# A change to a kernel

A Trainium2 kernel in raw Bass. Each change is traced through the code before it is run; then its result is given, and at the end why.

## The inputs

From the reference program:

~~~python
kernel_name = 'mk_adaln_ffn_d1_seqx_r4_41c87e'
~~~

The reference program's inputs, by name, type and shape:

~~~text
x: float32 [8, 512, 256]
itok_BxS_0_999: int32 [8, 512]
itok_BxS_0_4: int32 [8, 512]
cond_512: float32 [8, 128]
cond_64: float32 [8, 64]
fside_Bx32_0: float32 [8, 32]
mask_BxS_ik0: int32 [8, 512]
L0_cond_pw_g: float32 [250, 256]
L0_cond_pw_b: float32 [250, 256]
L0_cond_cp_g: float32 [5, 256]
L0_cond_cp_b: float32 [5, 256]
L0_cond_tm_g: float32 [5, 256]
L0_cond_tm_b: float32 [5, 256]
L0_cond_ms_g: float32 [3, 256]
L0_cond_ms_b: float32 [3, 256]
L0_cond_mem_W1: float32 [128, 256]
L0_cond_mem_b1: float32 [256]
L0_cond_mem_W2: float32 [256, 256]
L0_cond_mem_b2: float32 [256]
L0_cond_mem_g: float32 [256]
L0_cond_mem_be: float32 [256]
L0_cond_noi_W1: float32 [64, 256]
L0_cond_noi_b1: float32 [256]
L0_cond_noi_W2: float32 [256, 256]
L0_cond_noi_b2: float32 [256]
L0_cond_noi_g: float32 [256]
L0_cond_noi_be: float32 [256]
L0_cond_res_W1: float32 [32, 256]
L0_cond_res_b1: float32 [256]
L0_cond_res_W2: float32 [256, 256]
L0_cond_res_b2: float32 [256]
L0_cond_res_g: float32 [256]
L0_cond_res_be: float32 [256]
L0_cond_int_W1: float32 [1536, 256]
L0_cond_int_b1: float32 [256]
L0_cond_int_W2: float32 [256, 256]
L0_cond_int_b2: float32 [256]
L0_cond_int_g: float32 [256]
L0_cond_int_be: float32 [256]
L0_cond_aw: float32 [6]
L0_ffn_gate_w: float32 [16, 256]
L0_ffn_w1: float32 [16, 128, 256]
L0_ffn_w3: float32 [16, 128, 256]
L0_ffn_w2: float32 [16, 256, 128]
L0_ffn_sw1: float32 [128, 256]
L0_ffn_sw3: float32 [128, 256]
L0_ffn_sw2: float32 [256, 128]
~~~

## The kernel

This version passes the check below. Parts that the changes do not touch are left out, as marked.

~~~python
from contextlib import ExitStack
import numpy as np
import concourse.bass as bass
from concourse import mybir
F32 = mybir.dt.float32
F32R = mybir.dt.float32r
BF16 = mybir.dt.bfloat16
I32 = mybir.dt.int32
ALU = mybir.AluOpType
ACT = mybir.ActivationFunctionType
AX = mybir.AxisListType
P = 128
NB, S, D = 8, 512, 256
T = NB * S
TJ = S // P
KT = D // P
NE, TOPK, HID = 16, 4, 128
# ... lines 18 to 22 left out
COL_W, COL_TOK = D, D + NE
NACC = 2
NBLK = 80
assert P >= NBLK >= T * TOPK // BROWS + NE - 1 and NBLK % NACC == 0
BIG = 3.0e38
SEL = 64
NC, NM = 5, 3
EW = KT * 2 * HID + D
NLATE = 6
C_ID, C_UP, C_CAP, C_SEL, C_TOK, C_END = 0, 128, 256, 272, 273, 277
# ... lines 33 to 37 left out
def build(nc, x, pw_ids, sel_ids, pw_tab, consts, aw, int_w1, int_w2, int_b1, norm_bc,
          tabs, tab_b, gate, mlp_in, mlp_w1, mlp_w2, mlp_b2, mlp_cols, experts, out):
    xlist = nc.dram_tensor("xlist", [NE * CAP + BROWS, ROW], F32, kind="Internal").ap()
    accs = [nc.dram_tensor(f"acc{a}", [T + BROWS, D], F32, kind="Internal").ap() for a in range(NACC)]
    x_b = x.rearrange("(b j p) d -> p b j d", j=TJ, p=P)
    out_b = out.rearrange("(b j p) d -> p b j d", j=TJ, p=P)
    acc_b = [a[0:T, :].rearrange("(b j p) d -> p b j d", j=TJ, p=P) for a in accs]
    acc_r = [a[0:T, :].rearrange("(b r) d -> b r d", b=NB) for a in accs]
    x_r = x.rearrange("(b r) d -> b r d", b=NB)
    with ExitStack() as whole:
        sems = {}
        def sem(name):
            sems[name] = whole.enter_context(nc.semaphore(name))
            return sems[name]
        def psum(name, shape):
            return whole.enter_context(nc.psum_tensor(name, shape, F32))
        def sb(name, shape, dt=F32):
            return whole.enter_context(nc.sbuf_tensor(name, shape, dt))
        wff_at = -(-nc.sbuf_base // 32) * 32
        wff = sb("wff", [P, NE, 2, EW], F32R)
        cst = sb("cst", [P, C_END])
# ... lines 59 to 66 left out
        g.x_b, g.x_r, g.out_b, g.out_flat, g.acc_b, g.acc_r = x_b, x_r, out_b, out, acc_b, acc_r
        g.accs, g.xlist, g.pw_ids, g.sel_ids, g.pw_tab, g.consts = accs, xlist, pw_ids, sel_ids, pw_tab, consts
        g.aw, g.int_w1, g.int_w2, g.int_b1, g.norm_bc, g.tabs = aw, int_w1, int_w2, int_b1, norm_bc, tabs
        g.tab_b, g.gate, g.mlp_in, g.mlp_w1, g.mlp_w2, g.mlp_b2 = tab_b, gate, mlp_in, mlp_w1, mlp_w2, mlp_b2
        g.mlp_cols, g.experts, g.wff, g.cst, g.base = mlp_cols, experts, wff, cst, base
# ... lines 72 to 75 left out
def tokens_block(nc, g, sem):
    wff, cst, base, ident, xs = g.wff, g.cst, g.base, g.ident, g.xs
    T0, T1, G0, G1, H0, H1, Y0, Y1 = g.banks
    tb, gb, hb, yb = [T0, T1], [G0, G1], [H0, H1], [Y0, Y1]
    with ExitStack() as ctx:
        def sb(name, shape, dt=F32):
            return ctx.enter_context(nc.sbuf_tensor(name, shape, dt))
        wsh = sb("wsh", [P, 2, EW], F32R)
        wint = sb("wint", [P, 2, 8, D], F32R)
        wout = sb("wout", [P, 2, KT, D], F32R)
        wgate = sb("wgate", [P, 2, KT, NE], F32R)
        tab = sb("tab", [SEL, 4, D], F32R)
# ... lines 88 to 108 left out
        ve1, ve2, ve3 = (sb(f"ve{i}", [P, TJ]) for i in (1, 2, 3))
        rs1, rs2, rs3 = (sb(f"rs{i}", [P, TJ]) for i in (1, 2, 3))
# ... lines 111 to 135 left out
        raw = sb_at("raw", [P, 6, KT, D])
        wm = sb_at("wm", [P, KT, D])
        rawtab = sb_at("rawtab", [SEL, 4, D])
        tabhi = sb_at("tabhi", [SEL, 4, D], F32R)
        m_b2 = sb_at("m_b2", [96, D])
        rawtb = sb_at("rawtb", [P, 3, KT, SEL])
        rawo = sb_at("rawo", [P, KT, D])
# ... lines 143 to 145 left out
        rawg = sb_at("rawg", [P, KT, NE])
# ... lines 147 to 166 left out
        s_c1, s_c2, s_c3, s_c4, s_c5 = (sem(f"setup_in{i}") for i in range(5))
        s_stage = [sem("stage_in0"), sem("stage_in1")]
        s_split_hi, s_split_lo = sem("expert_hi"), sem("expert_lo")
        s_nm1, s_nm2 = sem("shift1"), sem("shift2")
        s_bn1, s_mv1, s_ve1, s_rs1 = sem("bn1"), sem("mv1"), sem("ve1"), sem("rstd1")
# ... lines 172 to 174 left out
        s_xT, s_xhT, s_hhT, s_g = sem("x_turned"), sem("xhat_turned"), sem("hhat_turned"), sem("gains")
        s_xhi, s_xlo, s_xhc, s_hhc = sem("x_hi"), sem("x_lo"), sem("xhat_copied"), sem("hhat_copied")
        s_oh, s_prod, s_phi, s_plo = sem("onehot"), sem("product"), sem("product_hi"), sem("product_lo")
# ... lines 178 to 184 left out
        s_h, s_ss, s_sa, s_ahi, s_alo = sem("shared_h"), sem("shared_silu"), sem("shared_act"), sem("shared_hi"), sem("shared_lo")
        s_ys, s_ysh, s_acc, s_st = sem("shared_y"), sem("shared_out"), sem("sums_begun"), sem("shared_stored")
        s_k, s_pk, s_ak, s_ek = sem("dve_setup"), sem("pool_setup"), sem("act_setup"), sem("pe_setup")
# ... lines 188 to 194 left out
                eng.wait_ge(sem, value)
                held(eng)
        LATE = NE - NLATE
        front_mem = [gt[:].rearrange("p j c -> p (j c)"), hhT[:].rearrange("p k s -> p (k s)"),
# ... lines 199 to 205 stand in the diff
            for e in of:
                r = eng.value_load(padrow[0:1, e:e + 1], min_val=e * CAP, max_val=e * CAP + T)
                eng.dma_start(g.xlist[bass.ds(r, BROWS), :].rearrange("(p t) c -> p t c", t=BT), padtile).then_inc(s_pads, 16)
        def batches(eng, step):
            for n in (0, 1):
                step(n, n, n > 0, True, True)
            with eng.Fori(0, NB // 2 - 2) as m:
                for q in (2, 3):
                    step(2 * m + q, q % 2, True, True, True)
            for n in (NB - 2, NB - 1):
                step(n, n % 2, True, n < NB - 1, False)
        block = ctx.enter_context(nc.Block())
        @block.sync
        def _(sp):
            def load_front(n):
                held_wait(sp, s_xh, TJ * n)
                held_wait(sp, s_xT, KT * n)
                sp.dma_start(xt[:], g.x_b[:, bass.ds(n, 1), :, :].rearrange("p o j d -> p (o j) d")).then_inc(s_x, 16)
                held_wait(sp, s_oh, n)
                sp.dma_start(ids[:], g.sel_ids[:, bass.ds(n, 1), :].rearrange("p o s -> p (o s)")).then_inc(s_ids, 16)
            def load_pid(n, par):
                held_wait(sp, s_gt, 16 * TJ * (n - 1))
                sp.dma_start(pid[:, par, :], g.pw_ids[:, bass.ds(n, 1), :].rearrange("p o j -> p (o j)")).then_inc(s_pid[par], 16)
            def load_chunk(c, e, s):
                held_wait(sp, s_split_hi, c - 1)
                held_wait(sp, s_split_lo, c - 1)
                sp.dma_start(stage[:, s, :], g.experts[bass.ds(e, 1), :, :].rearrange("o p c -> p (o c)")).then_inc(s_stage[s], 16)
            def start_sums(n):
                sp.dma_start(g.acc_r[1][bass.ds(n, 1), :, :], g.x_r[bass.ds(n, 1), :, :]).then_inc(s_acc, 16)
# ... lines 235 to 260 stand in the diff
                sp.dma_start(g.accs[a][T:T + BROWS, :], g.x_flat[0:BROWS, :]).then_inc(s_acc, 16)
            def step(n, par, prev, front, ahead):
                start_sums(n)
                c = n + SETUP_EXPERTS + 1
                if front:
                    load_chunk(c, c - 1, (par + SETUP_EXPERTS + 1) % 2)
                if ahead:
                    load_front(n + 2)
                    load_pid(n + 2, par)
# ... lines 270 to 285 stand in the diff
        @block.gpsimd
        def _(pool):
            pool.memset(neghalf[:], -0.5).then_inc(s_pk, 1)
            pool.memset(ones_bf[:], 1.0).then_inc(s_pk, 1)
            def rstd(rs, ve, s_ve, s_rs, n):
                pool.wait_ge(s_ve, n + 1)
                pool.tensor_tensor(rs[:], ve[:], neghalf[:, 0:TJ], ALU.pow).then_inc(s_rs, 1)
# ... lines 293 to 299 left out
            def shift(n):
                pool.wait_ge(s_u1, n + 1)
                pool.tensor_tensor(gt[:, :, 0:D], gt[:, :, 0:D], gt[:, :, D:2 * D], ALU.add).then_inc(s_u2, 1)
# ... lines 303 to 312 left out
            pool.wait_ge(s_pk, 2)
            rstd(rs1, ve1, s_ve1, s_rs1, 0)
            shift(0)
# ... lines 316 to 323 stand in the diff
                    rstd(rs2, ve2, s_ve2, s_rs2, n + 1)
                if prev:
                    scatter(n - 1, 1 - par, 0, 5)
                if ahead:
                    rstd(rs1, ve1, s_ve1, s_rs1, n + 2)
                if prev:
                    scatter(n - 1, 1 - par, 5, 11)
                rstd(rs3, ve3, s_ve3, s_rs3, n)
                if ahead:
                    gathers(n + 2, par)
                if prev:
# ... lines 335 to 337 left out
            for p in (0, 1):
                pool.wait_ge(s_sc[p], 16 * TOPK * TJ * (NB // 2))
        @block.scalar
        def _(act):
            def x_hi(n, h):
                if n is not None:
                    act.wait_ge(s_xT, KT * n + h + 1)
                    wait_past(act, s_hid, KT * n)
                    act.activation(xs[:, 0, h, :], tb[h][:], ACT.Copy).then_inc(s_xhi, 1)
            def x_norm(n):
                act.wait_ge(s_nm1, n + 1)
                wait_past(act, s_xhT, KT * n)
                held(act)
                for j in range(TJ):
                    act.activation(xh[:, j, :], xt[:, j, :], ACT.Identity, bias=nm1[:, j:j + 1],
                                   scale=rs1[:, j:j + 1]).then_inc(s_xh, 1)
            def h_norm(n):
                act.wait_ge(s_nm2, n + 1)
                held(act)
                for j in range(TJ):
                    act.activation(gt[:, j, 0:D], gt[:, j, 0:D], ACT.Identity, bias=nm2[:, j:j + 1],
                                   scale=rs2[:, j:j + 1]).then_inc(s_hh, 1)
            def xh_copy(n, h):
                act.wait_ge(s_xhT, KT * n + h + 1)
                wait_past(act, s_plo, 6 * n)
                wait_past(act, s_gate, n - 1)
                act.activation(xhT[:, h, :], tb[h][:], ACT.Copy).then_inc(s_xhc, 1)
            def hh_copy(n, h):
                act.wait_ge(s_hhT, KT * n + h + 1)
                act.activation(hhT[:, h, :], tb[h][:], ACT.Copy).then_inc(s_hhc, 1)
            def p_hi(n, q):
                act.wait_ge(s_prod, 6 * n + q + 1)
                act.activation(xs[:, 0, kslot(q), :], pbuf[q], ACT.Copy).then_inc(s_phi, 1)
            def silu(n, h):
# ... lines 372 to 375 left out
                act.activation(ssp[:, 0, h, :], sact[:, h, :], ACT.Copy).then_inc(s_shi, 1)
            def c_hi(n, h):
                act.wait_ge(s_cT, KT * n + h + 1)
                wait_past(act, s_h, 2 * n)
                act.activation(csp[:, 0, h, :], tb[h][:], ACT.Copy).then_inc(s_chi, 1)
            def logits_copy(n):
                act.wait_ge(s_lgT, n + 1)
                act.activation(lgT, Y0[0:NE, :], ACT.Copy).then_inc(s_lgc, 1)
# ... lines 384 to 390 left out
            def shared_hi(n, after):
                act.wait_ge(s_sa, n + 1)
                act.wait_ge(s_y2, TJ * after + TJ)
                act.activation(ssp[:, 0, 0, :], sact[:, 1, :], ACT.Copy).then_inc(s_ahi, 1)
            def shared_out(n):
                for b in (0, 1):
# ... lines 397 to 399 left out
                    act.activation(ysh[:, 2 * b:2 * b + 2, :].rearrange("p j d -> p (j d)"), hb[b][:], ACT.Copy).then_inc(s_ysh, 1)
            def split_hi(c, dst, s):
                act.wait_ge(s_stage[s], 16 * (c // 2 + 1))
                act.activation(dst, stage[:, s, :], ACT.Copy).then_inc(s_split_hi, 1)
            def split_hi_n(n, par):
                s = (par + SETUP_EXPERTS + 1) % 2
                act.wait_ge(s_stage[s], 8 * (n + SETUP_EXPERTS + 1 - s) + 16)
                held(act)
                act.activation(wff[:, bass.ds(n + SETUP_EXPERTS, 1), 0, :].rearrange("p o c -> p (o c)"),
# ... lines 409 to 415 stand in the diff
                for h in range(KT):
# ... lines 417 to 449 stand in the diff
                if front:
                    for h in (0, 1):
                        xh_copy(n + 1, h)
                if prev:
                    exps(n - 1)
                silu(n, 0)
                if front:
                    h_norm(n + 1)
# ... lines 458 to 472 left out
                if prev:
                    shared_hi(n - 1, n)
                if front:
                    for q in (4, 5):
                        p_hi(n + 1, q)
                if ahead:
                    x_norm(n + 2)
                if prev:
                    shared_out(n - 1)
# ... lines 482 to 487 stand in the diff
            for e in (LATE, LATE + 1):
                split_hi(e + 1, wff[:, e, 0, :], (e + 1) % 2)
            act.wait_ge(s_late, 16 * len(late_stage))
            for e, src in enumerate(late_stage, LATE + 2):
                act.activation(wff[:, e, 0, :], src, ACT.Copy).then_inc(s_split_hi, 1)
            pads(act, range(NE // 2, NE))
        @block.tensor
        def _(pe):
# ... lines 496 to 499 left out
            def turn(h, src):
                for j in range(TJ):
                    mm = pe.transpose(tb[h][:, j * P:(j + 1) * P], src(j, h), ident)
                return mm
            def turn_x(n):
                pe.wait_ge(s_x, 16 * (n + 1))
                for h in (0, 1):
                    pe.wait_ge(s_xhc, KT * n + h + 1)
                    turn(h, lambda j, h: xt[:, j, h * P:(h + 1) * P]).then_inc(s_xT, 1)
            def turn_xh(n):
                pe.wait_ge(s_xh, TJ * (n + 1))
                for h in (0, 1):
                    wait_past(pe, s_hhc, KT * (n - 1) + h + 1)
                    turn(h, lambda j, h: xh[:, j, h * P:(h + 1) * P]).then_inc(s_xhT, 1)
# ... lines 514 to 527 left out
            def gains(n, q):
                table, h = (1, 1, 2, 2, 0, 0)[q], q % 2
                pe.wait_ge(s_oh, n + 1)
                wait_past(pe, s_prod, 6 * n + q - 1)
                pe.matmul(gb[q % 2][:], tab[:, table, h * P:(h + 1) * P], oh[:], start=True, stop=True).then_inc(s_g, 1)
# ... lines 533 to 547 left out
            def second(n):
# ... lines 549 to 551 left out
                for j in range(TJ):
# ... lines 553 to 556 left out
                    pe.matmul(o, ones[:], tab[:, 3, :], start=False, stop=True).then_inc(s_y2, 1)
# ... lines 558 to 588 left out
            def shared_second(n):
                pe.wait_ge(s_ahi, n + 1)
                pe.wait_ge(s_alo, n + 1)
                for b in (0, 1):
                    for j in (2 * b, 2 * b + 1):
# ... lines 594 to 614 stand in the diff
                for k in range(KT):
# ... lines 616 to 623 stand in the diff
                mm = pe.transpose(Y1[:, k * 96:(k + 1) * 96], m_b2[0:96, k * P:(k + 1) * P], ident[0:96, 0:96])
            mm.then_inc(s_ek, 1)
            turn_hh(0)
            for q in range(4, 6):
                gains(0, q)
            pe.wait_ge(s_k, K_MT)
            for h in range(KT):
                for i in range(3):
                    for k in range(KT):
# ... lines 633 to 642 stand in the diff
                if front:
                    turn_xh(n + 1)
                if prev:
                    turn_logits(n - 1)
                hidden(n, 0)
                if prev:
                    ranks(n - 1)
                if front:
                    turn_x(n + 1)
                    for q in (0, 1):
                        gains(n + 1, q)
                hidden(n, 1, (0, 1, 4, 5))
                if front:
# ... lines 656 to 661 stand in the diff
                if prev:
                    shared_first(n - 1, n)
                if front:
                    for q in (4, 5):
                        gains(n + 1, q)
                turn_c(n, par, front)
                if prev:
                    shared_second(n - 1)
            batches(pe, step)
            logits(NB - 1)
# ... lines 672 to 680 left out
        def _(v):
            def stats(n, src, st, mv, ve, s_bn, s_mv, s_ve, s_src=None):
                for j in range(TJ):
                    if s_src is not None and j % 2 == 0:
                        v.wait_ge(s_src, TJ * n + j + 2)
                    v.bn_stats(st[:, j, :], src(j)).then_inc(s_bn, 1)
# ... lines 687 to 692 left out
                v.tensor_scalar(ve[:], mv[:, :, 1:2].rearrange("p j o -> p (j o)"), EPS, None, ALU.add).then_inc(s_ve, 1)
            def x_stats(n):
                v.wait_ge(s_x, 16 * (n + 1))
                stats(n, lambda j: xt[:, j, :], st1, mv1, ve1, s_bn1, s_mv1, s_ve1)
            def x_shift(n):
                v.wait_ge(s_rs1, n + 1)
                v.scalar_tensor_tensor(nm1[:], mv1[:, :, 0:1].rearrange("p j o -> p (j o)"), -1.0, rs1[:], ALU.mult,
                                       ALU.mult).then_inc(s_nm1, 1)
            def gain(n):
                v.wait_ge(s_gt, 16 * TJ * (n + 1))
                v.wait_ge(s_xh, TJ * (n + 1))
                v.tensor_tensor(gt[:, :, 0:D], gt[:, :, 0:D], xh[:], ALU.mult).then_inc(s_u1, 1)
            def h_stats(n):
                v.wait_ge(s_u2, n + 1)
                stats(n, lambda j: gt[:, j, 0:D], st2, mv2, ve2, s_bn2, s_mv2, s_ve2)
            def h_shift(n):
                v.wait_ge(s_rs2, n + 1)
                v.scalar_tensor_tensor(nm2[:], mv2[:, :, 0:1].rearrange("p j o -> p (j o)"), -1.0, rs2[:], ALU.mult,
                                       ALU.mult).then_inc(s_nm2, 1)
            def onehot(n):
                v.wait_ge(s_ids, 16 * (n + 1))
                wait_past(v, s_ohu, n)
                v.tensor_scalar(oh[:], ids[:], cst[0:SEL, C_SEL:C_SEL + 1], None, ALU.is_equal).then_inc(s_oh, 1)
            def x_lo(n, h):
                v.wait_ge(s_xhi, KT * n + h + 1)
                v.tensor_tensor(xs[:, 1, h, :], tb[h][:], xs[:, 0, h, :].bitcast(F32), ALU.subtract).then_inc(s_xlo, 1)
            def product(n, q):
                h = q % 2
                v.wait_ge(s_g, 6 * n + q + 1)
                v.wait_ge(s_xhc if q < 4 else s_hhc, KT * n + h + 1)
                wait_past(v, s_plo, 6 * (n - 1) + q + 1)
                v.tensor_tensor(pbuf[q], gb[q % 2][:], (xhT if q < 4 else hhT)[:, h, :], ALU.mult).then_inc(s_prod, 1)
            def p_lo(n, q):
                v.wait_ge(s_phi, 6 * n + q + 1)
                v.tensor_tensor(xs[:, 1, kslot(q), :], pbuf[q], xs[:, 0, kslot(q), :].bitcast(F32),
                                ALU.subtract).then_inc(s_plo, 1)
            def silu_lo(n, h):
                v.wait_ge(s_shi, KT * n + h + 1)
                v.tensor_tensor(ssp[:, 1, h, :], sact[:, h, :], ssp[:, 0, h, :].bitcast(F32), ALU.subtract).then_inc(s_slo, 1)
            def c_stats(n):
                stats(n, lambda j: yb[j // 2][:, (j % 2) * D:(j % 2 + 1) * D], st3, mv3, ve3, s_bn3, s_mv3, s_ve3, s_y2)
            def c_rows(n, par):
                for j in range(TJ):
                    v.scalar_tensor_tensor(pay[par][:, j, 0:D], yb[j // 2][:, (j % 2) * D:(j % 2 + 1) * D],
                                           mv3[:, j, 0:1], nbc[:, 0, :], ALU.subtract, ALU.mult).then_inc(s_c, 1)
                v.wait_ge(s_rs3, n + 1)
                v.wait_ge(s_c, TJ * (n + 1))
                for j in range(TJ):
                    v.scalar_tensor_tensor(pay[par][:, j, 0:D], pay[par][:, j, 0:D], rs3[:, j:j + 1], nbc[:, 1, :],
                                           ALU.mult, ALU.add).then_inc(s_cn, 1)
            def c_lo(n, h):
                v.wait_ge(s_chi, KT * n + h + 1)
                v.tensor_tensor(csp[:, 1, h, :], tb[h][:], csp[:, 0, h, :].bitcast(F32), ALU.subtract).then_inc(s_clo, 1)
            def top_first(n):
# ... lines 747 to 750 left out
                for j in range(TJ):
                    ins = v.max(top8[:, j, :], lg[:, j, 0:NE])
                ins.then_inc(s_top, 1)
# ... lines 754 to 757 left out
                for j in range(TJ):
                    ins = v.match_replace(repl[:, j, :], rep8[:, j, :], lg[:, j, :], -BIG)
                ins.then_inc(s_top, 1)
                v.tensor_tensor(ex[:], lg[:, :, 0:NE], top8[:, :, 0:1].broadcast_to((P, TJ, NE)), ALU.subtract).then_inc(s_top, 1)
                v.wait_ge(s_top, TOPS * n + 4)
                v.tensor_scalar(mask[:], repl[:, :, 0:NE], -BIG, None, ALU.is_equal).then_inc(s_top, 1)
            def top_second(n, par):
# ... lines 765 to 768 left out
                v.tensor_scalar(tok, tok, float(2 * S), None, ALU.add).then_inc(s_top, 1)
                v.wait_ge(s_top, TOPS * n + 7)
                v.tensor_reduce(exs[:], ex[:], AX.X, ALU.add).then_inc(s_top, 1)
                v.wait_ge(s_rank, n + 1)
                v.tensor_tensor(slot[:], Y1[:, 0:TJ * NE].rearrange("p (j e) -> p j e", j=TJ),
                                base[:].rearrange("p (o e) -> p o e", o=1).broadcast_to((P, TJ, NE)), ALU.add).then_inc(s_top, 1)
# ... lines 775 to 781 left out
                for j in range(TJ):
                    ins = v.max(slot8[:, j, :], slot[:, j, :])
                ins.then_inc(s_top, 1)
                v.tensor_tensor(base[:], base[:], Y1[:, TJ * NE:(TJ + 1) * NE], ALU.add).then_inc(s_top, 1)
                v.wait_ge(s_top, TOPS * n + 14)
                v.tensor_scalar(idx[par][:], slot8[:, :, 0:TOPK], -1.0, None, ALU.add).then_inc(s_idx, 1)
            def shared_act(n):
                v.wait_ge(s_ss, n + 1)
                v.wait_ge(s_h, 2 * n + 2)
                v.tensor_tensor(sact[:, 1, :], sact[:, 0, :], hb[1][:], ALU.mult).then_inc(s_sa, 1)
            def shared_lo(n):
                v.wait_ge(s_ahi, n + 1)
                v.tensor_tensor(ssp[:, 1, 0, :], sact[:, 1, :], ssp[:, 0, 0, :].bitcast(F32), ALU.subtract).then_inc(s_alo, 1)
            def split_lo(c, w, e, s):
                v.wait_ge(s_split_hi, c + 1)
                v.tensor_tensor(w[:, e, 1, :] if e is not None else w[:, 1, :], stage[:, s, :],
                                (w[:, e, 0, :] if e is not None else w[:, 0, :]).bitcast(F32), ALU.subtract).then_inc(s_split_lo, 1)
            def split_lo_n(n, par):
                s = (par + SETUP_EXPERTS + 1) % 2
                e = bass.ds(n + SETUP_EXPERTS, 1)
                v.wait_ge(s_split_hi, n + SETUP_EXPERTS + 2)
                v.tensor_tensor(wff[:, e, 1, :].rearrange("p o c -> p (o c)"), stage[:, s, :],
                                wff[:, e, 0, :].rearrange("p o c -> p (o c)").bitcast(F32), ALU.subtract).then_inc(s_split_lo, 1)
            count = [0]
            def r(ins):
                count[0] += 1
                ins.then_inc(s_route, 1)
            def known():
                v.wait_ge(s_route, count[0])
            def k(ins):
                count[0] += 1
                ins.then_inc(s_k, 1)
            def seen():
                v.wait_ge(s_k, count[0])
            v.memset(lg[:, :, NE:24], BIG)
            v.memset(rep8[:, :, TOPK:8], BIG)
            x_stats(0)
            v.wait_ge(s_c1, 48)
            seen()
            k(v.tensor_reduce(tmp[:, 2:3], awt, AX.X, ALU.max))
            k(v.tensor_copy(base[:], cst[:, C_CAP:C_CAP + NE]))
            seen()
            k(v.tensor_scalar(w6, awt, tmp[:, 2:3], None, ALU.subtract))
# ... lines 825 to 855 stand in the diff
            seen()
            k(v.bn_stats(tmp[0:96, 8:14], m_b2[:]))
            seen()
            k(v.bn_aggr(tmp[0:96, 14:16], tmp[0:96, 8:14]))
# ... lines 860 to 878 stand in the diff
                    ins = v.tensor_scalar(m_t[:, i, kt, :], Y1[:, kt * 96 + 32 * i:kt * 96 + 32 * i + NB],
# ... lines 880 to 905 stand in the diff
            count[0] += 2
            seen()
            for p in (0, 1):
                ins = v.tensor_scalar(pay[p][:, :, COL_TOK:COL_TOK + 1].bitcast(I32),
                                      cst[:, C_TOK:C_TOK + TJ].rearrange("p (j o) -> p j o", o=1), float((p - 2) * S),
                                      None, ALU.add)
# ... lines 912 to 919 stand in the diff
                if front:
                    gain(n + 1)
                if prev:
                    split_lo_n(n - 1, 1 - par)
                    top_first(n - 1)
                if front:
                    h_stats(n + 1)
                    onehot(n + 1)
                if prev:
# ... lines 929 to 958 left out
                if front:
                    for q in (4, 5):
                        product(n + 1, q)
                if prev:
                    shared_lo(n - 1)
                for h in (0, 1):
                    c_lo(n, h)
                if front:
                    for q in (4, 5):
                        p_lo(n + 1, q)
# ... lines 969 to 979 stand in the diff
                r(v.tensor_scalar(padtile[:, t, COL_TOK:COL_TOK + 1].bitcast(I32), cst[:, C_TOK:C_TOK + 1], float(BT),
                                  float(T + t), ALU.mult, ALU.add))
# ... lines 982 to 987 stand in the diff
            known()
            r(v.tensor_scalar(nblk, cnt, 1.0 / BROWS, (BROWS / 2 - 0.5) / BROWS, ALU.mult, ALU.add))
            known()
            r(v.tensor_scalar(nblk, nblk, 2.0 ** 23, None, ALU.add))
            known()
            r(v.tensor_scalar(nblk, nblk, 2.0 ** 23, None, ALU.subtract))
            known()
            r(v.tensor_copy(cum[0][:, NE:], nblk))
            src = 0
            for d in (1, 2, 4, 8):
                known()
                r(v.tensor_tensor(cum[1 - src][:, NE:], cum[src][:, NE:], cum[src][:, NE - d:2 * NE - d], ALU.add))
                src = 1 - src
# ... lines 1001 to 1006 left out
            r(v.tensor_reduce(start_blk, dblk, AX.X, ALU.add))
            known()
            r(v.tensor_tensor(start_blk, blk, start_blk, ALU.subtract))
            r(v.tensor_scalar(route[:, 1:2], route[:, 0:1], float(CAP), None, ALU.mult))
            known()
            r(v.scalar_tensor_tensor(route[:, 1:2], start_blk, float(BROWS), route[:, 1:2], ALU.mult, ALU.add))
            r(v.tensor_scalar(route[:, 0:1], route[:, 0:1], float(NE - 1), None, ALU.min))
            known()
            r(v.tensor_scalar(route[:, 1:2], route[:, 1:2], float(NE * CAP), None, ALU.min))
            assert count[0] == R_ROUTE, count
            v.wait_ge(s_cols, 1)
            v.tensor_copy(table[:].rearrange("p (q b) -> p q b", q=2), T0[0:1, 0:2 * P].rearrange("p (q b) -> p q b", q=2)[:, :, 0:NBLK]).then_inc(s_table, 1)
            v.wait_ge(s_table, 1)
            for e in (LATE, LATE + 1):
                split_lo(e + 1, wff, e, (e + 1) % 2)
# ... lines 1022 to 1028 stand in the diff
RING = 4
SKEW = 4
R_PAD, R_PADROW, R_ROUTE = 3, 4, 24
assert NBLK % RING == 0 and RING % NACC == 0 and SKEW == RING
def experts_block(nc, g, sem):
    wff, ident, table = g.wff, g.ident, g.table
    X, H, A, Y = g.banks[0:2], g.banks[2:4], g.banks[4:6], g.banks[6:8]
    with ExitStack() as ctx:
        def sb(name, shape, dt=F32):
            return ctx.enter_context(nc.sbuf_tensor(name, shape, dt))
# ... lines 1039 to 1049 left out
        s_add = [sem(f"added{i}") for i in range(NACC)]
# ... lines 1051 to 1064 left out
        def _(sp):
# ... lines 1066 to 1070 left out
            with sp.Fori(0, NBLK // (2 * RING) - 1) as m:
                for q in range(2 * RING):
                    sp.wait_ge(s_add[q % NACC], ADDED * (2 * RING // NACC) * m + ADDED * (q // NACC + 1))
# ... lines 1074 to 1076 left out
        def _(pool):
            def add(b, q, turn):
                pool.wait_ge(s_yout, b + 1)
                wait_past(pool, s_add[q % NACC], ADDED * turn)
                held(pool)
                for t in range(BT):
                    pool.indirect_dma_start(g.accs[q % NACC], bass.IndirectOffsetOnAxis(
                        ap=rows[q][:, t, COL_TOK:COL_TOK + 1].bitcast(I32), axis=0), y[q % RING][:, t, :], None,
                        compute_op=ALU.add).then_inc(s_add[q % NACC], 16)
# ... lines 1086 to 1090 left out
            for a in range(NACC):
                pool.wait_ge(s_add[a], ADDED * (NBLK // NACC))
        @block.scalar
        def _(act):
            def step(s, q, on):
                if on[4]:
                    b, i = s - SKEW, (q - SKEW) % RING
                    act.wait_ge(s_y, b + 1)
                    wait_past(act, s_add[i % NACC], (s - q) * (ADDED // NACC) + ADDED * ((q - SKEW - RING) // NACC + 1))
                    held(act)
                    act.activation(y[i][:].rearrange("p t d -> p (t d)"), Y[i % 2][:], ACT.Copy).then_inc(s_yout, 1)
                if on[0]:
                    act.wait_ge(s_xT, s + 1)
                    act.activation(xT[q % 2][:, 0, :], X[q % 2][:], ACT.Copy).then_inc(s_xhi, 1)
# ... lines 1105 to 1108 left out
                if on[2]:
                    b, i = s - 2, q % 2
                    act.wait_ge(s_aT, b + 1)
                    act.activation(aT[i][:, 0, :], A[i][:, 0:BROWS], ACT.Copy).then_inc(s_ahi, 1)
            schedule(act, step)
        @block.tensor
        def _(pe):
# ... lines 1116 to 1153 left out
        def _(v):
            def step(s, q, on):
                if on[0]:
                    i = q % 2
                    v.wait_ge(s_xhi, s + 1)
                    v.tensor_tensor(xT[i][:, 1, :], X[i][:], xT[i][:, 0, :].bitcast(F32), ALU.subtract).then_inc(s_xlo, 1)
                if on[1]:
# ... lines 1161 to 1164 left out
                    for t in range(BT):
                        ins = v.scalar_tensor_tensor(
                            act_t[i][:, t, :], sil[i][:, t, :], rows[(q - 1) % (2 * RING)][:, t, bass.ds(e + COL_W, 1)],
                            H[i][:, t * 2 * HID + HID:(t + 1) * 2 * HID], ALU.mult, ALU.mult)
                    ins.then_inc(s_act, 1)
                if on[2]:
                    b, i = s - 2, q % 2
                    v.wait_ge(s_ahi, b + 1)
                    v.tensor_tensor(aT[i][:, 1, :], A[i][:, 0:BROWS], aT[i][:, 0, :].bitcast(F32), ALU.subtract).then_inc(s_alo, 1)
# ... lines 1174 to 1203 stand in the diff
    from concourse import mybir as _mybir
    from concourse.bass_utils import run_bass_kernel_spmd as _run
    a = {k: _np.asarray(v) for k, v in inputs.items()}
    f32 = _np.float32
# ... lines 1208 to 1244 left out
        for q, part in enumerate(("_b1", "_g", "_be")):
# ... lines 1246 to 1258 left out
        "int_w1": ktiles(cond("int_W1")).reshape(P, 6, KT, D),
# ... lines 1260 to 1276 left out
~~~

## The check

Each version is built for the chip and then run in the instruction-level simulator with its race detector on. The run must end, and the outputs must be finite and agree with the reference within bounds. A version can fail by a data race, a semaphore race, a deadlock, NaN or inf, wrong values, a read of memory that it has not written, or a refusal by the build. The simulator fills memory that was never written with NaN and refuses most reads of bytes that still belong to an earlier tile.

## Change 1, to the kernel above

~~~diff
--- before.py
+++ after.py
@@ -199,7 +199,7 @@
                      prod[:].rearrange("p q s -> p (q s)")]
         late_stage = [front_mem[0][:, 0:EW], front_mem[0][:, EW:2 * EW], front_mem[1][:, 0:EW], front_mem[2][:, 0:EW]]
         assert len(late_stage) == NLATE - 2
-        SETUP_EXPERTS = 3
+        SETUP_EXPERTS = 1
         NCHUNK = NE + 1
         def pads(eng, of):
             eng.wait_ge(s_route, R_PADROW)
@@ -235,26 +235,26 @@
             def store_shared(n):
                 held_wait(sp, s_ysh, KT * (n + 1))
                 sp.dma_start(g.acc_b[0][:, bass.ds(n, 1), :, :].rearrange("p o j d -> p (o j) d"), ysh[:]).then_inc(s_st, 16)
+            load_pid(0, 0)
             load_front(0)
-            load_pid(0, 0)
-            load_pid(1, 1)
             sp.dma_start(cst[:], g.consts).then_inc(s_c1, 16)
             sp.dma_start(awt, g.aw).then_inc(s_c1, 16)
             sp.dma_start(rawtab[:], g.tabs).then_inc(s_c1, 16)
-            sp.dma_start(raw[:], g.int_w1).then_inc(s_c2, 16)
             sp.dma_start(m_in, g.mlp_in).then_inc(s_c3, 16)
             sp.dma_start(m_cols, g.mlp_cols).then_inc(s_c3, 16)
             sp.dma_start(m_w1[:], g.mlp_w1).then_inc(s_c3, 16)
             sp.dma_start(m_w2[:], g.mlp_w2).then_inc(s_c3, 16)
             sp.dma_start(m_b2[:], g.mlp_b2).then_inc(s_c3, 16)
+            sp.dma_start(raw[:], g.int_w1).then_inc(s_c2, 16)
             sp.dma_start(rawtb[:], g.tab_b).then_inc(s_c4, 16)
             sp.dma_start(b1, g.int_b1).then_inc(s_c4, 16)
             sp.dma_start(nbc[:], g.norm_bc).then_inc(s_c5, 16)
             sp.dma_start(rawg[:], g.gate).then_inc(s_c5, 16)
             sp.dma_start(rawo[:], g.int_w2).then_inc(s_c5, 16)
+            load_pid(1, 1)
+            load_front(1)
             for c in (0, 1):
                 load_chunk(c, (c - 1) % NCHUNK, c % 2)
-            load_front(1)
             for c in range(2, SETUP_EXPERTS + 1):
                 load_chunk(c, c - 1, c % 2)
             for a in range(NACC):
@@ -270,16 +270,18 @@
                 if prev:
                     store_shared(n - 1)
             batches(sp, step)
-            for e in (LATE, LATE + 1):
+            for e in range(SETUP_EXPERTS + NB - 1, LATE):
                 load_chunk(e + 1, e, (e + 1) % 2)
             sp.wait_ge(s_hhT, KT * NB)
             sp.wait_ge(s_plo, 6 * NB)
             for e, dst in enumerate(late_stage, LATE + 2):
                 sp.dma_start(dst, g.experts[e, :, :]).then_inc(s_late, 16)
-            store_shared(NB - 1)
+            for e in (LATE, LATE + 1):
+                load_chunk(e + 1, e, (e + 1) % 2)
             pads(sp, range(0, NE // 2))
             sp.wait_ge(s_route, R_PAD)
             sp.dma_start(g.xlist[NE * CAP:NE * CAP + BROWS, :].rearrange("(p t) c -> p t c", t=BT), padtile).then_inc(s_pads, 16)
+            store_shared(NB - 1)
             sp.wait_ge(s_acc, 16 * (NACC + NB))
             sp.wait_ge(s_st, 16 * (NB + 1))
             sp.wait_ge(s_pads, 16 * (NE + 1))
@@ -316,8 +318,8 @@
             rstd(rs2, ve2, s_ve2, s_rs2, 0)
             pool.wait_ge(s_k, K_MVE)
             pool.tensor_tensor(tmp[0:96, 1:2], tmp[0:96, 0:1], neghalf[0:96, 0:1], ALU.pow).then_inc(s_pk, 1)
+            rstd(rs1, ve1, s_ve1, s_rs1, 1)
             gathers(1, 1)
-            rstd(rs1, ve1, s_ve1, s_rs1, 1)
             def step(n, par, prev, front, ahead):
                 if front:
                     shift(n + 1)
@@ -409,7 +411,15 @@
                                stage[:, s, :], ACT.Copy).then_inc(s_split_hi, 1)
             act.wait_ge(s_k, K_AWD)
             act.activation(w6, w6, ACT.Exp).then_inc(s_ak, 1)
+            act.wait_ge(s_c1, 48)
+            act.activation(tabhi[:], rawtab[:], ACT.Copy).then_inc(s_ak, 1)
             x_norm(0)
+            for h in (0, 1):
+                xh_copy(0, h)
+            for h in (0, 1):
+                x_hi(0, h)
+            for q in range(2):
+                p_hi(0, q)
             act.wait_ge(s_ek, 1)
             act.wait_ge(s_c3, 80)
             for i in range(3):
@@ -417,33 +427,28 @@
                     ins = act.activation(m_h[:, i, h, :], H0[:, (i * KT + h) * 32:(i * KT + h) * 32 + 32], ACT.Silu,
                                          bias=m_cols[:, 0, h, i:i + 1])
             ins.then_inc(s_ak, 1)
-            act.wait_ge(s_c1, 48)
-            act.activation(tabhi[:], rawtab[:], ACT.Copy).then_inc(s_ak, 1)
             act.sem_inc(s_st, 16)
-            for h in (0, 1):
-                xh_copy(0, h)
-            for h in (0, 1):
-                x_hi(0, h)
             act.wait_ge(s_k, K_WM)
             for k, src in enumerate((wm[:], raw[:, 0, :, :], raw[:, 1, :, :], raw[:, 5, :, :])):
                 ins = act.activation(wint[:, 0, KT * k:KT * k + KT, :], src, ACT.Copy)
             ins.then_inc(s_ak, 1)
-            for q in range(4):
+            h_norm(0)
+            for q in range(2, 4):
                 p_hi(0, q)
-            h_norm(0)
             for h in (0, 1):
                 hh_copy(0, h)
+            x_norm(1)
             act.wait_ge(s_ek, 3)
             act.wait_ge(s_k, K_TAB)
             act.activation(tabhi[:, 0, :], Y0[0:SEL, 0:D], ACT.Copy).then_inc(s_ak, 1)
+            for q in range(4, 6):
+                p_hi(0, q)
             act.wait_ge(s_c5, 48)
             act.activation(wgate[:, 0, :, :], rawg[:], ACT.Copy)
             act.activation(wout[:, 0, :, :], rawo[:], ACT.Copy).then_inc(s_ak, 1)
-            for q in range(4, 6):
-                p_hi(0, q)
-            x_norm(1)
             for c in range(SETUP_EXPERTS + 1):
                 split_hi(c, wsh[:, 0, :] if c == 0 else wff[:, c - 1, 0, :], c % 2)
+            act.wait_ge(s_k, K_END)
             def step(n, par, prev, front, ahead):
                 if prev:
                     logits_copy(n - 1)
@@ -482,6 +487,8 @@
             batches(act, step)
             logits_copy(NB - 1)
             exps(NB - 1)
+            for e in range(SETUP_EXPERTS + NB - 1, LATE):
+                split_hi(e + 1, wff[:, e, 0, :], (e + 1) % 2)
             shared_silu(NB - 1, NB - 1)
             shared_hi(NB - 1, NB - 1)
             shared_out(NB - 1)
@@ -594,21 +601,24 @@
                         mm = three(hb[b][:, (j % 2) * D:(j % 2 + 1) * D], lambda w: ssp[:, w, 0, j * P:(j + 1) * P],
                                    lambda w: wsh[:, w, KT * 2 * HID:EW])
                     mm.then_inc(s_ys, 1)
+            pe.wait_ge(s_c1, 48)
+            turn_xh(0)
+            turn_x(0)
+            pe.wait_ge(s_k, K_TAB)
+            for q in range(2):
+                gains(0, q)
             pe.wait_ge(s_c3, 80)
             for i in range(3):
                 for h in range(KT):
                     mm = pe.matmul(H0[:, (i * KT + h) * 32:(i * KT + h) * 32 + 32], m_w1[:, i, h * P:(h + 1) * P],
                                    m_in[:, i, :], start=True, stop=True)
             mm.then_inc(s_ek, 1)
-            pe.wait_ge(s_ak, 2)
+            pe.wait_ge(s_ak, 3)
             for i in range(3):
                 for k in range(KT):
                     mm = pe.matmul(H1[32 * i:32 * i + 32, 0:D], m_h[:, i, k, :], m_w2[:, i, k, :],
                                    start=(k == 0), stop=(k == KT - 1))
             mm.then_inc(s_ek, 1)
-            pe.wait_ge(s_c1, 48)
-            turn_xh(0)
-            turn_x(0)
             pe.wait_ge(s_c4, 32)
             pe.wait_ge(s_k, K_WM)
             for q, (t, w) in enumerate(((0, 0), (1, 1), (2, 5))):
@@ -616,8 +626,7 @@
                     mm = pe.matmul(Y0[0:SEL, 0:D], rawtb[:, t, k, :], raw[:, w, k, :], start=(q + k == 0),
                                    stop=(q == 2 and k == KT - 1))
             mm.then_inc(s_ek, 1)
-            pe.wait_ge(s_k, K_TAB)
-            for q in range(4):
+            for q in range(2, 4):
                 gains(0, q)
             pe.wait_ge(s_k, K_MLN)
             for k in range(KT):
@@ -633,10 +642,7 @@
                         mm = pe.matmul(H0[:, h * NB:(h + 1) * NB], raw[:, 2 + i, k, h * P:(h + 1) * P], m_t[:, i, k, :],
                                        start=(i + k == 0), stop=(i == 2 and k == KT - 1))
             mm.then_inc(s_ek, 1)
-            pe.wait_ge(s_k, K_END)
-            pe.wait_ge(s_ak, 6)
-            pe.wait_ge(s_split_hi, 1)
-            pe.wait_ge(s_split_lo, 1)
+            pe.wait_ge(s_k, K_VB)
             def step(n, par, prev, front, ahead):
                 if prev:
                     logits(n - 1)
@@ -656,6 +662,11 @@
                     for q in (2, 3):
                         gains(n + 1, q)
                 hidden(n, 1, (6, 7, 2, 3))
+                if not prev:
+                    pe.wait_ge(s_k, K_END)
+                    pe.wait_ge(s_ak, 6)
+                    pe.wait_ge(s_split_hi, 1)
+                    pe.wait_ge(s_split_lo, 1)
                 second(n)
                 if front:
                     turn_hh(n + 1)
@@ -825,31 +836,37 @@
             assert count[0] == K_AWD, count
             k(v.tensor_copy(upper[:], cst[:, C_UP:C_UP + P]))
             k(v.tensor_scalar(ones[:], cst[0:SEL, C_UP:C_UP + P], 0.0, 1.0, ALU.mult, ALU.add))
+            x_shift(0)
             v.wait_ge(s_ak, 1)
             k(v.tensor_reduce(tmp[:, 3:4], w6, AX.X, ALU.add))
-            x_shift(0)
-            gain(0)
             seen()
             k(v.reciprocal(tmp[:, 4:5], tmp[:, 3:4]))
             seen()
             k(v.tensor_scalar(w6, w6, tmp[:, 4:5], None, ALU.mult))
+            onehot(0)
+            v.wait_ge(s_ak, 2)
+            v.tensor_copy(tab[0:32, :, :], tabhi[0:32, :, :])
+            k(v.tensor_tensor(tab[32:64, :, :], rawtab[32:64, :, :], tabhi[32:64, :, :].bitcast(F32), ALU.subtract))
+            assert count[0] == K_TAB, count
+            for h in (0, 1):
+                x_lo(0, h)
+            for q in range(2):
+                product(0, q)
+            for q in range(2):
+                p_lo(0, q)
+            gain(0)
             seen()
             v.wait_ge(s_c2, 16)
             for i in range(6):
                 ins = v.tensor_scalar(raw[:, i, :, :], raw[:, i, :, :], w6[:, i:i + 1], None, ALU.mult)
             k(ins)
-            onehot(0)
-            for h in (0, 1):
-                x_lo(0, h)
+            h_stats(0)
             seen()
             k(v.tensor_tensor(wm[:], raw[:, 2, :, :], raw[:, 3, :, :], ALU.add))
             seen()
             k(v.tensor_tensor(wm[:], wm[:], raw[:, 4, :, :], ALU.add))
             assert count[0] == K_WM, count
-            v.wait_ge(s_ak, 3)
-            v.tensor_copy(tab[0:32, :, :], tabhi[0:32, :, :])
-            k(v.tensor_tensor(tab[32:64, :, :], rawtab[32:64, :, :], tabhi[32:64, :, :].bitcast(F32), ALU.subtract))
-            assert count[0] == K_TAB, count
+            h_shift(0)
             v.wait_ge(s_ek, 2)
             v.wait_ge(s_c3, 80)
             k(v.tensor_tensor(m_b2[:], H1[0:96, 0:D], m_b2[:], ALU.add))
@@ -860,19 +877,17 @@
             seen()
             k(v.tensor_scalar(tmp[0:96, 0:1], tmp[0:96, 15:16], EPS, None, ALU.add))
             assert count[0] == K_MVE, count
-            for q in range(2):
-                product(0, q)
-            for q in range(2):
-                p_lo(0, q)
-            h_stats(0)
             v.wait_ge(s_pk, 3)
             k(v.tensor_scalar(m_b2[:], m_b2[:], tmp[0:96, 14:15], tmp[0:96, 1:2], ALU.subtract, ALU.mult))
             assert count[0] == K_MLN, count
+            x_stats(1)
             for q in range(2, 4):
                 product(0, q)
-            for q in range(2, 4):
-                p_lo(0, q)
-            h_shift(0)
+            v.wait_ge(s_ak, 4)
+            for q, src in enumerate((wm[:], raw[:, 0, :, :], raw[:, 1, :, :], raw[:, 5, :, :])):
+                ins = v.tensor_tensor(wint[:, 1, KT * q:KT * q + KT, :], src, wint[:, 0, KT * q:KT * q + KT, :].bitcast(F32),
+                                      ALU.subtract)
+            k(ins)
             v.wait_ge(s_ek, 4)
             for i in range(3):
                 for kt in range(KT):
@@ -880,26 +895,25 @@
                                           m_cols[:, 1, kt, i:i + 1], m_cols[:, 2, kt, i:i + 1], ALU.mult, ALU.add)
             k(ins)
             assert count[0] == K_MT, count
-            v.wait_ge(s_ak, 4)
-            for q, src in enumerate((wm[:], raw[:, 0, :, :], raw[:, 1, :, :], raw[:, 5, :, :])):
-                ins = v.tensor_tensor(wint[:, 1, KT * q:KT * q + KT, :], src, wint[:, 0, KT * q:KT * q + KT, :].bitcast(F32),
-                                      ALU.subtract)
-            k(ins)
+            x_shift(1)
+            for q in range(2, 4):
+                p_lo(0, q)
             for q in range(4, 6):
                 product(0, q)
-            for q in range(4, 6):
-                p_lo(0, q)
             v.wait_ge(s_ak, 5)
             v.tensor_copy(btab[0:32, :], tabhi[0:32, 0, :])
             k(v.tensor_tensor(btab[32:64, :], Y0[32:64, 0:D], tabhi[32:64, 0, :].bitcast(F32), ALU.subtract))
-            v.wait_ge(s_ak, 6)
-            v.tensor_tensor(wgate[:, 1, :, :], rawg[:], wgate[:, 0, :, :].bitcast(F32), ALU.subtract)
-            k(v.tensor_tensor(wout[:, 1, :, :], rawo[:], wout[:, 0, :, :].bitcast(F32), ALU.subtract))
+            for q in range(4, 6):
+                p_lo(0, q)
             v.wait_ge(s_ek, 5)
             v.wait_ge(s_c4, 32)
             for h in range(KT):
                 ins = v.tensor_scalar(vbias[:, h, :], H0[:, h * NB:(h + 1) * NB], b1[:, h:h + 1], None, ALU.add)
             k(ins)
+            assert count[0] == K_VB, count
+            v.wait_ge(s_ak, 6)
+            v.tensor_tensor(wgate[:, 1, :, :], rawg[:], wgate[:, 0, :, :].bitcast(F32), ALU.subtract)
+            k(v.tensor_tensor(wout[:, 1, :, :], rawo[:], wout[:, 0, :, :].bitcast(F32), ALU.subtract))
             seen()
             for p in (0, 1):
                 v.memset(pay[p][:, :, D:ROW], 0.0).then_inc(s_k, 1)
@@ -912,8 +926,6 @@
             k(ins)
             assert count[0] == K_END, count
             seen()
-            x_stats(1)
-            x_shift(1)
             for c in range(SETUP_EXPERTS + 1):
                 split_lo(c, wsh if c == 0 else wff, None if c == 0 else c - 1, c % 2)
             def step(n, par, prev, front, ahead):
@@ -969,11 +981,7 @@
             batches(v, step)
             top_first(NB - 1)
             top_second(NB - 1, 1)
-            shared_act(NB - 1)
-            shared_lo(NB - 1)
             count[0] = 0
-            cap1 = cst[:, C_CAP:C_CAP + NE]
-            blk = cst[:, C_TOK:C_TOK + 1]
             r(v.memset(padtile, 0.0))
             known()
             for t in range(BT):
@@ -982,6 +990,12 @@
             assert count[0] == R_PAD, count
             r(v.tensor_scalar(padrow, base[0:1, :], -1.0, None, ALU.add))
             assert count[0] == R_PADROW, count
+            shared_act(NB - 1)
+            shared_lo(NB - 1)
+            for e in range(SETUP_EXPERTS + NB - 1, LATE):
+                split_lo(e + 1, wff, e, (e + 1) % 2)
+            cap1 = cst[:, C_CAP:C_CAP + NE]
+            blk = cst[:, C_TOK:C_TOK + 1]
             r(v.tensor_tensor(cnt, base[:], cap1, ALU.subtract))
             for c in cum:
                 r(v.memset(c[:, 0:NE], 0.0))
@@ -1022,7 +1036,7 @@
             for e, src in enumerate(late_stage, LATE + 2):
                 v.wait_ge(s_split_hi, e + 2)
                 v.tensor_tensor(wff[:, e, 1, :], src, wff[:, e, 0, :].bitcast(F32), ALU.subtract).then_inc(s_split_lo, 1)
-K_AWD, K_WM, K_TAB, K_MVE, K_MLN, K_MT, K_END = 3, 11, 12, 16, 17, 18, 25
+K_AWD, K_TAB, K_WM, K_MVE, K_MLN, K_MT, K_VB, K_END = 3, 9, 12, 16, 17, 19, 21, 25
 TOPS = 14
 def kslot(q):
     return (4, 5, 6, 7, 2, 3)[q]
@@ -1174,30 +1188,26 @@
             schedule(v, step)
 def sum_block(nc, g, sem):
     with ExitStack() as ctx:
-        parts = [[ctx.enter_context(nc.sbuf_tensor(f"part{i}_{a}", [P, TJ, D], F32)) for a in range(NACC)] for i in (0, 1)]
-        s_part = [sem("parts_in0"), sem("parts_in1")]
-        s_sum, s_out = sem("sums"), [sem("out0"), sem("out1")]
+        parts = [[ctx.enter_context(nc.sbuf_tensor(f"part{n}_{a}", [P, TJ, D], F32)) for a in range(NACC)] for n in range(NB)]
+        s_part = [sem(f"parts_in{n}") for n in range(NB)]
+        s_sum, s_out = sem("sums"), sem("out")
         block = ctx.enter_context(nc.Block())
         @block.sync
         def _(sp):
             for n in range(NB):
-                if n >= 2:
-                    sp.wait_ge(s_out[n % 2], 16 * (n // 2))
                 for a in range(NACC):
-                    sp.dma_start(parts[n % 2][a][:], g.acc_b[a][:, n, :, :]).then_inc(s_part[n % 2], 16)
-            for i in (0, 1):
-                sp.wait_ge(s_out[i], 16 * (NB // 2))
+                    sp.dma_start(parts[n][a][:], g.acc_b[a][:, n, :, :]).then_inc(s_part[n], 16)
         @block.scalar
         def _(act):
             for n in range(NB):
                 act.wait_ge(s_sum, n + 1)
-                act.dma_start(g.out_b[:, n, :, :], parts[n % 2][0][:]).then_inc(s_out[n % 2], 16)
+                act.dma_start(g.out_b[:, n, :, :], parts[n][0][:]).then_inc(s_out, 16)
+            act.wait_ge(s_out, 16 * NB)
         @block.vector
         def _(v):
             for n in range(NB):
-                p = parts[n % 2]
-                v.wait_ge(s_part[n % 2], 16 * NACC * (n // 2 + 1))
-                v.tensor_tensor(p[0][:], p[0][:], p[1][:], ALU.add).then_inc(s_sum, 1)
+                v.wait_ge(s_part[n], 16 * NACC)
+                v.tensor_tensor(parts[n][0][:], parts[n][0][:], parts[n][1][:], ALU.add).then_inc(s_sum, 1)
 def kernel(**inputs):
     import numpy as _np
     import concourse.bacc as _bacc
~~~

### Trace

1. The hunks, in order.
- `SETUP_EXPERTS` goes 3 → 1: `wff` expert indices, `stage` slots, `s_stage`, `s_split_hi`, `s_split_lo`.
- SP setup: `load_pid(0,0)` comes first, `raw` loads later, `load_pid(1,1)` and `load_front(1)` precede the chunks. SP tail: new chunk loads, and `store_shared(NB - 1)` moves last.
- Pool: `rstd(rs1, …, 1)` moves before `gathers(1, 1)`.
- ACT setup: `tabhi`, `xh_copy`, `x_hi`, `p_hi`, `h_norm`, `x_norm(1)` are reordered; `K_END` is waited for after the splits. ACT tail: new splits.
- PE setup: turns of block 0 and two gains come early; the loop starts at `K_VB`, and the `K_END` group moves before `second(0)`.
- DVE setup is reordered; in the tail the pad rows precede `shared_act`, and new splits follow.
- `K_*` constants are renumbered.
- `sum_block`: 16 part tiles, eight input semaphores, one output semaphore.

2. Do the constants match the increments? AWD 3; `upper` 4, `ones` 5, sum 6, reciprocal 7, `w6` 8, `tab` 9 = `K_TAB`. `raw` 10, two `wm` adds 12 = `K_WM`. `m_b2` 13, bn_stats 14, bn_aggr 15, EPS 16 = `K_MVE`. Normalised `m_b2` 17 = `K_MLN`. `wint` low 18, `m_t` 19 = `K_MT`. `btab` 20, `vbias` 21 = `K_VB`. `wout` 22, two memsets 24, token column 25 = `K_END`. All asserts hold.
`s_ak` is exp 1, `tabhi` 2, `m_h` 3, `wint` 4, `tabhi[:,0]` 5, `wout` 6. PE waits 3 for `m_h`; DVE waits 2, 4, 5, 6 for the matching products. These agree.

3. Expert chunks. Setup takes chunk 0 (expert 16, shared) and chunk 1 (expert 0); `range(2, 2)` is empty. Step n loads chunk n+2, expert n+1, slot par. For n=0: chunk 2, slot 0, waiting for one split of each kind, namely chunk 0. For n=6: chunk 8, expert 7, slot 0.
`split_hi_n(n)` waits `8 * (n + 2 - s) + 16`. At n=0 that is 32, the second load of slot 0 (chunks 0, 2); at n=1 it is 32 on slot 1 (chunks 1, 3); at n=6 it is 80, for chunks 0, 2, 4, 6, 8. `split_lo_n` waits n+3 high splits, right for chunk n+2. `split_lo_n(n - 1, …)` covers n-1 = 0..6, experts 1..7.
The tail's `range(8, 10)` gives chunk 9 in slot 1 and chunk 10 in slot 0; `split_hi` waits 80 and 96, which are five and six loads. Chunks 11 and 12 follow, then the four `late_stage` experts. All 16 are covered.

4. Can the tail lock up? SP's chunk 10 needs nine splits, all made by step 7. ACT's splits 9 and 10 therefore need nothing of the DVE tail from `shared_act` on. `shared_silu` follows on ACT, so DVE's `shared_act` passes and its `split_lo` 9, 10 free the slots for chunks 11, 12. SP then does the pads, whose `s_route` 4 DVE reached earlier, and `store_shared` waits on ACT's `shared_out`, which precedes ACT's late splits. There is no cycle.

5. Can setup lock up? ACT: `x_norm(0)` needs `x_shift(0)`, which now precedes DVE's `s_ak` 1 wait. PE turns xh, ACT copies, PE turns x, ACT `x_hi`. DVE reaches `K_TAB` with `s_ak` 2, PE issues gains 0, 1, DVE does the products, ACT `p_hi`, DVE `p_lo`. PE then supplies `s_ek` 1; ACT's `m_h` gives `s_ak` 3; PE gives `s_ek` 2.
DVE: `gain(0)`, then Pool `shift(0)`, `h_stats(0)`, Pool `rstd(rs2)`, `h_shift(0)`, `K_MVE`, Pool's `s_pk` 3, `K_MLN`, `x_stats(1)`. The last needs `s_x` 32: `load_front(1)` waits `s_xh` 4, `s_xT` 2, `s_oh` 1, all produced already. Pool's next instruction is `rstd(rs1,1)`, so `gathers(1,1)` cannot hold it back.
Next DVE makes products 2, 3, then `s_ak` 4, given before `h_norm(0)`; `s_ek` 4 needs only `K_MLN` and gains 2, 3. `x_shift(1)` releases ACT's `x_norm(1)`; `hh_copy(0)` precedes that on ACT and needs only PE's `turn_hh(0)`. Products 4, 5 come before DVE's `s_ak` 5, and ACT gives 5 before `p_hi` 4, 5. `s_ek` 5 needs `K_MT`. `K_END` is reached without any PE or ACT step. No cycle.

6. Are reused buffers safe with block 1 starting earlier? `xt`: load 1 follows `s_xT` 2 and `s_xh` 4. `rs1`, `nm1`: rewritten after `x_stats(1)`, hence after `s_xh` 4. `ve1`: Pool's read of block 0 ended before `x_shift(0)` passed `s_rs1`. `xh`: `x_norm(1)` waits `s_xhT` 2 and `s_nm1` 2; `gain(0)` completed before Pool's `shift(0)`, whose result `h_stats(0)` awaited, ahead of `x_shift(1)`. `tabhi[:,0]`: ACT waits `K_TAB`, after DVE read the old bytes. All close.

7. PSUM banks when PE enters step 0 at 21. H0 was read last by `vbias`, count 21. H1 was read at 13, Y1 by `m_t` at 19, Y0 by `btab` at 20. `turn_xh(1)` waits `s_hhc` 1 and 2 for T0, T1. `turn_hh(0)` follows `x_lo(0)` through `h_shift`, `h_norm`, `s_hh`, as far as its left-out waits show. `gains(0,2)` waits one product, `gains(1,0)` waits five. The Trainium skill wants any two engines on one bank and quadrant ordered; these are.
`hidden(0, …)` uses `wint` (18) and `btab` (20), both within 21. `second(0)` uses `wout` (22), and the moved group `if not prev` waits 25 first. ACT's silu uses `vbias` after its own `K_END`.

8. Does an early split hit setup memory laid over `wff`? Formerly `x_norm(1)` came after `K_END` through `x_shift(1)`, so ACT's splits did too. Now `split_hi(1)` writes `wff[:, 0, 0, :]`, bytes 0..3071, with no `K_END` wait ahead of it. The `sb_at` offsets are left out. If `raw` begins at the base, those bytes are `raw[:,0]` and half of `raw[:,1]`: PE's read closes by `s_ek` 3, and DVE's `wint` low read precedes product 4, which ACT's `p_hi(0,4)` awaited. Then it is safe. `rawo` or `rawg` there would race, but nothing printed puts them there. Expert 0's low half comes after `K_END` on DVE, and experts 1 upward after ACT's new wait. Open only in the unseen offsets.

9. DVE tail: `padtile` is now written before `shared_act(7)`. It is used as a view whose base is left out; were it part of `sact`, values would break, but no printed line says so. `base` is final, since the `idx` write awaited `TOPS * n + 14`. `cap1` and `blk` are still defined before use.

10. `sum_block`: `s_part[n]` gets exactly two loads and waits 32; `s_out` gets eight stores and only the total 128 is awaited, the safe form by the Trainium skill's DMA page. Space: 16 × 4096 = 65536, `wff` 98304, `xs` 32768 taking eight slots of 2048 bytes twice, `cst` 1108, in all 197716 of about 212,800, with small items besides. It fits by more than 10 KiB on what is printed. Five more semaphores are modest.

11. Weighing. Counts, chunk slots, banks and both tails close. The riskiest new access is ACT's `split_hi(1)` into `wff` expert 0 before `K_END`; for `raw` it closes by `act.wait_ge(s_ek, 3)` and `p_hi(0, 4)`. The remaining doubt is a race through an unseen overlay. A pass is forecast.

Verdict before the run: it passes the check (chance of passing: 75 in 100).

### Result

The version passed the check.

## Why change 1 passed

A near version failed with a data race:

~~~text
PsumBankConflict: PSUM bank conflict (core 0): DVE READ(bank4) and the earlier PE WRITE(bank4) both use PSUM bank 4, partitions 0-31, and nothing orders them: the earlier instruction is PE instruction #83 and engine DVE is only synchronized with PE instructions through #62.
Prior Instruction I-1739 :  PE Matmult out=[dt.float32@bank4_set:[[512, 128], [1, 512]]] in=[dt.float32r@wff_set+22016:[[24576, 128], [1, 512]], dt.float32r@wint_set+1280:[[4096, 128], [1, 128]]] start_tensor_calc=False stop_tensor_calc=False tile_size=(128, 128) tile_position=(0, 0) 
[cut]
~~~

From that version to this one (the hunks that bear on the fault; 6 others are left out):

~~~diff
--- before.py
+++ after.py
@@ -639,5 +643,5 @@
                                        start=(i + k == 0), stop=(i == 2 and k == KT - 1))
             mm.then_inc(s_ek, 1)
-            pe.wait_ge(s_k, K_BT)
+            pe.wait_ge(s_k, K_VB)
             def step(n, par, prev, front, ahead):
                 if prev:
@@ -900,10 +904,6 @@
             v.tensor_copy(btab[0:32, :], tabhi[0:32, 0, :])
             k(v.tensor_tensor(btab[32:64, :], Y0[32:64, 0:D], tabhi[32:64, 0, :].bitcast(F32), ALU.subtract))
-            assert count[0] == K_BT, count
             for q in range(4, 6):
                 p_lo(0, q)
-            v.wait_ge(s_ak, 6)
-            v.tensor_tensor(wgate[:, 1, :, :], rawg[:], wgate[:, 0, :, :].bitcast(F32), ALU.subtract)
-            k(v.tensor_tensor(wout[:, 1, :, :], rawo[:], wout[:, 0, :, :].bitcast(F32), ALU.subtract))
             v.wait_ge(s_ek, 5)
             v.wait_ge(s_c4, 32)
@@ -911,4 +911,8 @@
                 ins = v.tensor_scalar(vbias[:, h, :], H0[:, h * NB:(h + 1) * NB], b1[:, h:h + 1], None, ALU.add)
             k(ins)
+            assert count[0] == K_VB, count
+            v.wait_ge(s_ak, 6)
+            v.tensor_tensor(wgate[:, 1, :, :], rawg[:], wgate[:, 0, :, :].bitcast(F32), ALU.subtract)
+            k(v.tensor_tensor(wout[:, 1, :, :], rawo[:], wout[:, 0, :, :].bitcast(F32), ALU.subtract))
             seen()
             for p in (0, 1):
@@ -1026,10 +1032,10 @@
             v.tensor_copy(table[:].rearrange("p (q b) -> p q b", q=2), T0[0:1, 0:2 * P].rearrange("p (q b) -> p q b", q=2)[:, :, 0:NBLK]).then_inc(s_table, 1)
             v.wait_ge(s_table, 1)
-            for e in range(SETUP_EXPERTS + NB - 1, LATE + 2):
+            for e in (LATE, LATE + 1):
                 split_lo(e + 1, wff, e, (e + 1) % 2)
             for e, src in enumerate(late_stage, LATE + 2):
                 v.wait_ge(s_split_hi, e + 2)
                 v.tensor_tensor(wff[:, e, 1, :], src, wff[:, e, 0, :].bitcast(F32), ALU.subtract).then_inc(s_split_lo, 1)
-K_AWD, K_TAB, K_WM, K_MVE, K_MLN, K_MT, K_BT, K_END = 3, 9, 12, 16, 17, 19, 20, 25
+K_AWD, K_TAB, K_WM, K_MVE, K_MLN, K_MT, K_VB, K_END = 3, 9, 12, 16, 17, 19, 21, 25
 TOPS = 14
 def kslot(q):
~~~

The easiest place to break is bank 4, H0, at the handover from setup to the loop. DVE's last setup read of it is `v.tensor_scalar(vbias[:, h, :], H0[:, h * NB:(h + 1) * NB], ...)`, which raises `s_k` to 21. The first `hidden` matmuls then overwrite the bank. The change removes the old `K_END` wait before the loop, and `pe.wait_ge(s_k, K_VB)` with `K_VB` 21 holds PE until that read is done.

The near version waited for `K_BT`, 20, which reaches only as far as `btab`'s read of Y0; `wgate`, `wout` (21) and `vbias` (22) came later. The message shows it: DVE READ(bank4) against PE WRITE(bank4), a matmul with a `wint` operand and a [1, 512] output, with DVE synchronised with PE only through #62 while the write is #83. The pair is not named by source line, but likely is `vbias` and a `hidden(0, ...)` matmul. The passing version moves `vbias` ahead of `wgate` and `wout`, so waiting for it does not wait for them. The old kernel was protected by `K_END`, 25.

The rule: two engines on one bank and quadrant must be ordered. The message and the PSUM skill page agree, the page adding that different columns do not help.

On a chip. No chip run of this version is shown, and a pass in the simulator leaves that open.

The trace in hindsight. The forecast was right. Step 7 decided it: "H0 was read last by `vbias`, count 21", equal to `K_VB`. Step 11 ranked the early `split_hi(1)` as riskiest instead.

Step 5 is false in "`K_END` is reached without any PE or ACT step": DVE passes `s_ek` 5 before 21 and `s_ak` 6 before 22. Its conclusion stands, since ACT gives 6 after `p_hi(0, 5)` and needs no `K_END` for it.

Step 10 guessed that `xs` is separate from `wff`. The message's operand at `wff_set+22016` likely is an `xs` slot, so 197716 likely counts 32768 bytes twice.

Steps 8 and 9 rested on left-out offsets. The run settles both for the simulator.

To carry over. When a setup wait at the head of a loop is lowered to a smaller count, list each PSUM bank the first trip writes, find the other engine's last setup read of it, and check that the new count includes that read.
